# A change to a kernel

A Trainium2 kernel in raw Bass. Each change is traced through the code before it is run; then its result is given, and at the end why.

## The inputs

The reference program's inputs, by name, type and shape:

~~~text
x: float32 [512, 768]
src: int32 [8704]
dst: int32 [8704]
edge_type_3: int32 [8704]
edge_type_4: int32 [8704]
L0_gnn_W1: float32 [768, 6144]
L0_gnn_a_src1: float32 [8, 768]
L0_gnn_a_dst1: float32 [8, 768]
L0_gnn_b1: float32 [6144]
L0_gnn_W2: float32 [6144, 768]
L0_gnn_a_src2: float32 [1, 768]
L0_gnn_a_dst2: float32 [1, 768]
L0_gnn_b2: float32 [768]
L1_gnn_W1: float32 [3, 768, 768]
L1_gnn_q1: float32 [768, 4]
L1_gnn_k1: float32 [768, 4]
L1_gnn_b1: float32 [768]
L1_gnn_W2: float32 [3, 768, 768]
L1_gnn_q2: float32 [768, 1]
L1_gnn_k2: float32 [768, 1]
L1_gnn_b2: float32 [768]
L2_gnn_W1: float32 [4, 768, 768]
L2_gnn_root1: float32 [768, 768]
L2_gnn_b1: float32 [768]
L2_gnn_W2: float32 [4, 768, 768]
L2_gnn_root2: float32 [768, 768]
L2_gnn_b2: float32 [768]
L2_gnn_W3: float32 [4, 768, 768]
L2_gnn_root3: float32 [768, 768]
L2_gnn_b3: float32 [768]
L3_gnn_W1: float32 [768, 768]
L3_gnn_b1: float32 [768]
L3_gnn_W2: float32 [768, 768]
L3_gnn_b2: float32 [768]
~~~

## The kernel

This version passes the check below. Parts that the changes do not touch are left out, as marked.

~~~python
from contextlib import ExitStack
import concourse.bass as bass
import numpy as np
from concourse import mybir
F32 = mybir.dt.float32
F32R = mybir.dt.float32r
BF16 = mybir.dt.bfloat16
F16 = mybir.dt.float16
I16 = mybir.dt.int16
I32 = mybir.dt.int32
ALU = mybir.AluOpType
ACT = mybir.ActivationFunctionType
P = 128
N = 512
D = 768
E = 8704
NB = N // P
KB = D // P
HW = D // 2
HEADS0 = 8
HEADS1 = 4
REL3 = 3
REL4 = 4
# ... lines 24 to 38 left out
    early = ctx.enter_context(nc.sbuf_tensor("early", [P, NB * D + 8 * HW], F32))
# ... lines 40 to 53 left out
WT_PIECES = 2 * 3
# ... lines 55 to 63 left out
def count_and_weigh(nc, shared, x, weights, attn1, bias_rows, counts, masks, flag):
    edges, wkq, hidden_bias = shared["edges"], shared["wkq"], shared["hidden_bias"]
    with ExitStack() as ctx:
        def sb(name, shape, dt):
            return ctx.enter_context(nc.sbuf_tensor(name, shape, dt))
        def sem(name):
            return ctx.enter_context(nc.semaphore(name))
# ... lines 71 to 78 left out
        early, raw_in, res_in = shared["early"]
# ... lines 80 to 102 left out
        ps = ctx.enter_context(nc.psum_tensor("count_ps", [P, 2, NB, N], F32))
# ... lines 104 to 188 left out
        def _(pool):
# ... lines 190 to 195 left out
            for group in range(last):
# ... lines 197 to 204 left out
                else:
                    nc.gpsimd.tensor_tensor(packed[:, slot], packed[:, slot], whole[:, slot], ALU.subtract).then_inc(summed, 1)
                    pool.wait_ge(unpacked, group)
                    nc.gpsimd.tensor_tensor(sum_b[:, pair % 2], sum_b[:, pair % 2], whole[:, slot], ALU.add).then_inc(summed, 1)
                    steps += 2
                    pool.wait_ge(summed, steps)
                    nc.gpsimd.tensor_tensor(sum_a[:, pair % 2], sum_a[:, pair % 2], packed[:, slot],
                                            ALU.add).then_inc(unpacked, 1)
                if g == per_pair - 1:
                    pool.wait_ge(scaled, pair + 1)
                    if pair == 0:
                        nc.gpsimd.tensor_tensor(total[:], sum_a[:, 0], sum_b[:, 0], ALU.add).then_inc(total_done, 1)
                    else:
                        pool.wait_ge(total_done, 1)
                        nc.gpsimd.tensor_tensor(total[:], total[:], sum_a[:, 1], ALU.add).then_inc(summed, 1)
                        steps += 1
                        pool.wait_ge(summed, steps)
                        nc.gpsimd.tensor_tensor(total[:], total[:], sum_b[:, 1], ALU.add).then_inc(total_done, 1)
        @block.scalar
        def _(act):
            def copy(dst, src, bias=0.0, scale=1.0):
                return nc.scalar.activation(dst, src, ACT.Copy, bias=bias, scale=scale)
# ... lines 227 to 279 left out
        def _(dve):
# ... lines 281 to 301 left out
            def round_group(group):
# ... lines 303 to 307 left out
                nc.vector.tensor_scalar(sum_b[:, pair % 2] if g == 0 else whole[:, group % 2], packed[:, group % 2],
                                        ROUND, -ROUND, ALU.add, ALU.add).then_inc(rounded, 1)
# ... lines 310 to 325 left out
            for m in range(NB):
                dve.wait_ge(tile_read, NB * last + m + 1)
                nc.vector.tensor_scalar(whole[:, slot, m], packed[:, slot, m], ROUND, -ROUND, ALU.add, ALU.add).then_inc(last_whole, 1)
# ... lines 329 to 332 left out
            for m in range(NB):
                dve.wait_ge(last_part, m + 1)
                nc.vector.tensor_tensor(sum_a[:, 0, m], sum_a[:, 0, m], packed[:, slot, m], ALU.add).then_inc(last_a, 1)
            for m in range(NB):
                nc.vector.tensor_tensor(sum_b[:, 0, m], sum_b[:, 0, m], whole[:, slot, m], ALU.add).then_inc(last_b, 1)
# ... lines 338 to 468 left out
def graph_layers(nc, shared, x, weights, attn0, attn1, attn2, bias_cols, bias_rows, counts, masks, flag, kept, out):
# ... lines 470 to 472 left out
    with ExitStack() as ctx:
        def sb(name, shape, dt):
            return ctx.enter_context(nc.sbuf_tensor(name, shape, dt))
        def sem(name):
            return ctx.enter_context(nc.semaphore(name))
        with nc.sbuf_tensor("last_raw", [P, WT_PIECES, 2, HW], F32) as last_raw:
            pass
        cols_x = sb("cols_x", [P, 2, KB, N], F32R)
        with nc.sbuf_tensor("second_resid", [P, 2, KB * N], F32) as second_resid:
            pass
        wide = [sb("wide0", [P, 2, KB * N], F32R)]
        with nc.sbuf_tensor("first_resid", [P, 2, KB * N], F32) as first_resid:
            pass
        wide += [sb(f"wide{i}", [P, 2, KB * N], F32R) for i in (1, 2)]
        prob = sb("prob", [P, 2, NB, N], F32R)
        w_pair = sb("w_pair", [P, 2, 2, KB, HW], F32R)
        early, raw_in, res_in = shared["early"]
        stored, last_stored = shared["stores"]
# ... lines 491 to 496 stand in the diff
        r_den = sb("r_den", [P, N], F32)
        den_cols = sb("den_cols", [P, N // TURN_BLOCK], F32)
        alpha = sb("alpha", [P, N], F32R)
        ident = shared["ident"]
        ones = sb("ones", [P, P], F32R)
        sel = sb("sel", [P, 3 * 8], F32R)
        pick = sb("pick", [4, 2], F32R)
        b_cols = sb("b_cols", [P, HEADS0 * KB + KB], F32)
        al_part = sb("al_part", [P, 8, NB], F32)
        al = sb("al", [P, 2, 2, NB], F32)
# ... lines 507 to 524 left out
        rows = [wide[i][:].rearrange("p a (m f) -> p a m f", m=NB) for i in range(3)]
# ... lines 526 to 529 left out
        cols_y = [wide[i][:].rearrange("p a (k n) -> p a k n", k=KB) for i in (2, 1)]
        prob_sets = [prob, cols_x]
        count16 = [multi[:, 1024 * r:1024 * (r + 1)].bitcast(I16).rearrange("p (m n) -> p m n", m=NB) for r in range(3)]
        vec = multi[:, 1024:1024 + 2 * D].rearrange("p (a f) -> p a f", a=2)
        vec4 = multi[:].rearrange("p (a f) -> p a f", a=NB)
        resid = multi[:].rearrange("p (m f) -> p m f", m=NB)
        scale_bc = multi[:, 1024:].rearrange("p (r n) -> p r n", r=REL4)
        y_tiles = [yt[:, 0], yt[:, 1], multi[:, 2560:2560 + N]]
# ... lines 538 to 541 left out
        uv_sets2 = [(r_den[:], v_bc[:]), (acc_flat[:, 2 * D:2 * D + N], acc_flat[:, 2 * D + N:2 * D + 2 * N])]
        y_ring1 = [yt[:, 0], yt[:, 1], acc_flat[:, 2 * N:3 * N]]
        y_ring = [yt[:, 0], yt[:, 1], hv.rearrange("p a n -> p (a n)")[:, 0:N]]
        cnt16 = mask[:].bitcast(I16)
        kq_cols = shared["kq_cols"]
        wt_raw = acc_flat.rearrange("p (i a f) -> p i a f", i=4, a=2)
# ... lines 548 to 553 stand in the diff
        yt_row = yt[:].rearrange("p a n -> p (a n)")[:, 0:D]
        b_row = yt[:].rearrange("p a n -> p (a n)")[:, 0:D]
        xt_row = xt[:].rearrange("p a n -> p (a n)")[:, 0:D]
        ps = ctx.enter_context(nc.psum_tensor("ps", [P, 8, N], F32))
# ... lines 558 to 561 left out
        tile_copied = sem("tile_copied")
        rows_ready = sem("rows_ready")
# ... lines 564 to 566 left out
        agg_read = sem("agg_read")
        misc_done = sem("misc_done")
        kc_ready = sem("kc_ready")
# ... lines 570 to 575 stand in the diff
        max_done = sem("max_done")
        b_used = sem("b_used")
        diag_added = sem("diag_added")
# ... lines 579 to 582 left out
        x_mid = sem("x_mid")
# ... lines 584 to 597 left out
        wk_done = sem("late_done")
        wk_hi = sem("late_row_hi")
# ... lines 600 to 609 left out
        cnt_lo = sem("cnt_lo")
# ... lines 611 to 640 left out
        def _(sp):
# ... lines 642 to 652 left out
            sp.dma_start(vec, attn0[0:1].partition_broadcast(P)).then_inc(vec_in, 16)
# ... lines 654 to 675 left out
        def _(pool):
# ... lines 677 to 696 left out
            def relation_low(first_tile, first_pass, ahead=None):
                for r in range(REL3):
                    for u in range(8):
# ... lines 700 to 703 left out
                        pool.wait_ge(tile_copied, first_tile + 8 * r + u + 1)
                        low_of(rows[r][:, 1, m, part], hv[:, m % 2], rows[r][:, 0, m, part]).then_inc(rows_low, 1)
# ... lines 706 to 713 left out
            for i, (h, s, c) in enumerate(items):
# ... lines 715 to 719 left out
                if c is None:
                    low_of(prob[:, 1, s % 4, :], y_ring1[i % 3], prob[:, 0, s % 4, :]).then_inc(x_lo, 1)
# ... lines 722 to 724 left out
                else:
                    f, part = PIECES[2 * h + c]
                    low_of(cols_x[part, 1, f, :], y_ring1[i % 3][part], cols_x[part, 0, f, :]).then_inc(x_lo, 1)
# ... lines 728 to 733 left out
            for i in range(8):
                m, part = i // 2, slice(i % 2 * HW, (i % 2 + 1) * HW)
                pool.wait_ge(acc_scaled, i + 1)
                nc.gpsimd.tensor_tensor(acc[:, m, part], acc[:, m, part], resid1[:, m, part], ALU.add).then_inc(resid_added, 1)
# ... lines 738 to 741 left out
        def _(pe):
            def product(j, m, left, free, value, turned=None, ready=None):
                if free is not None:
                    pe.wait_ge(free, value)
                for k in range(KB):
                    if turned is not None and m == 0:
                        pe.wait_ge(turn_lo, turned + k + 1)
                    if ready is not None:
                        pe.wait_ge(ready[0], ready[1] + k + 1)
                    if m == 0 and k % 2 == 0:
                        pe.wait_ge(w_low, j * 3 + (k // 2 + 1))
                    for a, b in ((0, 0), (0, 1), (1, 0)):
                        mm = nc.tensor.matmul(ps[:, m, 0:HW], left[:, a, k, m * P:(m + 1) * P], w_pair[:, slot_of[0], b, k, :],
                                              start=(k == 0 and a + b == 0), stop=(k == KB - 1 and a == 1))
                mm.then_inc(prod_done, 1)
# ... lines 757 to 765 left out
            def spread_source():
                nc.tensor.matmul(ps[:, 7, :], ones[0:2, :], q_rows[0:2, :], start=True, stop=True).then_inc(misc_done, 1)
# ... lines 768 to 805 left out
            def late_weights():
                for g in range(WT_GROUPS + 1):
                    if g == 1:
                        pe.wait_ge(rows_ready, 14)
# ... lines 810 to 813 left out
            def turn_late_weights():
                pe.wait_ge(rows_ready, 16)
# ... lines 816 to 822 left out
            def head(h, parity, j_rows, j_out, with_next, with_last):
                if with_next:
                    for u in range(8):
                        n, m = u // 4, u % 4
                        slot_of[0] = n
# ... lines 828 to 836 stand in the diff
                                pe.wait_ge(rd_done, h)
                            turn_source()
                        elif u == (1 if with_last else 2):
                            pe.wait_ge(q_ready, h * 2 + 1)
                            if with_last:
# ... lines 842 to 849 left out
                if with_last:
                    out_product(h - 1, j_out, tile_copied if with_next else None, None if with_next else h)
                else:
# ... lines 853 to 861 stand in the diff
                pe.wait_ge(rows_ready, h * 8 + 8)
                for f in range(KB):
                    if with_last or f >= 2:
                        pe.wait_ge(agg_read, h * 6 + (f - 1))
                    for s in range(NB):
                        for a, b in ((0, 0), (0, 1), (1, 0)):
                            mm = nc.tensor.matmul(ps[:, 4 + f % 2, :], rows[parity][:, a, s, f * P:(f + 1) * P], prob[:, b, s, :],
                                                  start=(s + a + b == 0), stop=(s == NB - 1 and a == 1))
                    mm.then_inc(agg_done, 1)
            def out_product(x_head, j, before, small_of=None):
                if before is tile_copied:
                    pe.wait_ge(x_lo, x_head * 10 + 10)
                for u in range(8):
# ... lines 875 to 881 stand in the diff
                    if small_of is not None:
                        h = small_of
# ... lines 884 to 895 left out
            for u in range(8):
                slot_of[0] = u // 4
                if u < 4:
                    product(0, u % 4, cols_x, None, 0, turned=0)
                else:
                    product(1, u % 4, cols_x, rows_ready, u % 4 + 1)
# ... lines 902 to 944 left out
            def row_sums(source, weights_of, x_base, first_sem, first_value, units, small=(), dotted=None, late=None):
                for s in range(NB):
# ... lines 947 to 953 left out
                    for m in range(NB):
                        if s == 0:
                            pe.wait_ge(first_sem, first_value + m)
                            if dotted is not None:
                                pe.wait_ge(rows_ready, dotted + m)
# ... lines 959 to 1086 left out
            pe.wait_ge(tile_copied, 86)
            rounds = REL3 * HEADS1
            for g in range(rounds):
# ... lines 1090 to 1096 left out
                elif h == 1 and r == 0:
                    pe.wait_ge(tile_copied, 88)
# ... lines 1099 to 1131 left out
            for r in range(REL3):
                for u in range(8):
                    n, m = u // 4, u % 4
                    slot_of[0] = n
                    if r or n:
                        pe.wait_ge(rows_ready, 64 + 8 * r + 4 * n - 4 + m + 1)
# ... lines 1138 to 1184 left out
            def edge_sums(number, cnt, back=None, scaled=cols_done, first_back=0):
                pe.wait_ge(cnt_lo, cnt)
                for f in range(KB):
                    t = number * KB + f
                    if t >= 2:
                        pe.wait_ge(y_done, t - 1)
                    if number < REL4 and f == 1:
                        pe.wait_ge(deg_read, number + 1)
# ... lines 1193 to 1197 left out
                    nc.tensor.matmul(bank, rows[0][:, 0, 0, f * P:(f + 1) * P], prob[:, 0, 0, :], start=True, stop=False)
                    with pe.If(many > 0):
                        for s in range(NB):
                            for a in range(2):
                                nc.tensor.matmul(bank, rows[0][:, a, s, f * P:(f + 1) * P], prob[:, 1, s, :], start=False, stop=False)
                    for s in range(NB):
                        for a in range(2):
                            if s + a:
                                mm = nc.tensor.matmul(bank, rows[0][:, a, s, f * P:(f + 1) * P], prob[:, 0, s, :],
                                                      start=False, stop=(s + a == NB))
                    mm.then_inc(edge_done, 1)
            def source_sums(number, cnt, split, banks):
                pe.wait_ge(cnt_lo, cnt)
                for s in range(NB):
                    pe.wait_ge(rows_split, split + s + 1)
                    for f in range(KB):
                        for a in range(2):
                            if s + a < NB:
                                nc.tensor.matmul(ps[:, banks[f], :], rows[0][:, a, s, f * P:(f + 1) * P], prob[:, 0, s, :],
                                                 start=(s + a == 0), stop=False, skip_group_check=True)
                for f in range(KB):
                    bank = ps[:, banks[f], :]
                    with pe.If(many > 0):
                        for s in range(NB):
                            for a in range(2):
                                nc.tensor.matmul(bank, rows[0][:, a, s, f * P:(f + 1) * P], prob[:, 1, s, :],
# ... lines 1224 to 1239 stand in the diff
                    n, m = u // 4, u % 4
                    slot_of[0] = n
                    product(j + n, m, left, acc_added, added + 4 * n - 4 + m + 1, turned=turned if u == 0 else None,
# ... lines 1243 to 1261 left out
                        meanwhile[f]()
            added = 72
            pe.wait_ge(row_read, 32)
# ... lines 1265 to 1276 stand in the diff
            column_product(44, cols_x, True, False, KB * 2, meanwhile={2: first_degrees, 3: first_sums, 4: lambda: next_degrees(0)})
            for layer in range(3):
                for r in range(REL4):
# ... lines 1280 to 1283 left out
                    if r == 0:
                        left, turned = cols_x, KB * (2 + layer)
                    else:
                        pe.wait_ge(y_lo, KB * (4 * layer + r))
                        left, turned = cols_y[(r - 1) % 2], None
                    if layer < 2:
                        more = {KB - 2: lambda: next_degrees(r)} if layer == 0 and r + 1 < REL4 else {}
# ... lines 1291 to 1294 left out
                pe.wait_ge(y_lo, KB * (4 * layer + 4))
                if layer < 2:
# ... lines 1297 to 1303 stand in the diff
            pe.wait_ge(sd_ready, SD_BASE[2])
            pe.wait_ge(acc_added, added - 2)
            source_sums(12, 13, NB * 2, GCN_BANK)
            column_product(74, cols_y[0], True, True, back=(cols_scaled, 0), ready=KB * 12)
            edge_sums(13, 13, KB * 2, cols_scaled, KB * 2)
            layer_product(76, cols_y[0], added, ready=(y_lo, KB * 13))
        @block.scalar
        def _(act):
            def copy(dst, src):
                return nc.scalar.activation(dst, src, ACT.Copy)
# ... lines 1314 to 1319 left out
            def copy_tile(j, m, n, q, dst, first=False, lows=None, dots_done=None, direct=False):
                act.wait_ge(prod_done, j * 4 + (m + 1))
                if not first and not direct:
                    act.wait_ge(rows_ready, q - 1 if dots_done is None else dots_done)
                if lows is not None and lows > 1:
                    act.wait_ge(rows_low, lows - 1)
                if not direct:
                    copy(hv[:, m % 2], ps[:, m, 0:HW])
                copy(dst[:, 0, m, n * HW:(n + 1) * HW], ps[:, m, 0:HW]).then_inc(tile_copied, 1)
# ... lines 1329 to 1348 left out
            def high(w, y, dst, part=slice(0, P)):
                act.wait_ge(x_mid, w + 1)
                copy(dst, y[part]).then_inc(x_hi, 1)
            def turn(count):
                for f in range(KB):
                    act.wait_ge(turn_done, count + f + 1)
                    copy(cols_x[:, 0, f, :], ps[:, 4 + f % 4, :]).then_inc(turn_hi, 1)
# ... lines 1356 to 1361 left out
                    copy(wt_cols[g % 2], ps[:, 4 + g % 2, :]).then_inc(wt_copied, 1)
            def head(h, parity, j_rows, j_out, with_next, with_last):
# ... lines 1364 to 1370 stand in the diff
                            if not with_last:
                                split_high(j_rows + 1, 1)
                        elif u == 3:
                            split_high(j_rows + 2, 0)
# ... lines 1375 to 1378 left out
                    if with_last:
                        split_high(j_rows + 3, 1)
                    else:
                        copy_weights(0, 4)
                    act.wait_ge(rows_ready, h * 8 + 16)
                    act.dma_start(vec, attn0[bass.ds(h + 2, 1)].partition_broadcast(P)).then_inc(vec_in, 16)
# ... lines 1385 to 1388 left out
                for s in range(NB + 1):
                    if not with_last:
                        copy_weights(4 + s, 5 + s)
                    if s < NB:
# ... lines 1393 to 1398 stand in the diff
                    split_high(j_out + 3, 1)
                else:
                    split_high(j_rows + 3, 1)
# ... lines 1402 to 1407 left out
                for f in range(KB + 1):
                    if f < KB:
                        elu_exponential(h * 10 + (4 + f), f % 2, y_tiles[f % 3], b_cols[:, bass.ds(h * KB + f, 1)])
                    if f >= 1:
                        high(h * 10 + (4 + f - 1), y_tiles[(f - 1) % 3], cols_y[0][:, 0, f - 1, :])
            for u in range(8):
                copy_tile(u // 4, u % 4, u // 4, u, rows[0], direct=True)
                if u == 3:
                    split_high(2, 0)
            act.wait_ge(rows_ready, 8)
            act.dma_start(vec, attn0[1:2].partition_broadcast(P)).then_inc(vec_in, 16)
# ... lines 1419 to 1424 left out
            act.wait_ge(agg_done, KB * HEADS0)
# ... lines 1426 to 1428 left out
            for m in range(NB):
                act.wait_ge(acc_added, 64 + NB + m + 1)
                copy(rows[0][:, 0, m, :], acc[:, m, :]).then_inc(rows_top, 1)
# ... lines 1432 to 1437 left out
            for s in range(NB + 1):
# ... lines 1439 to 1444 left out
                if s == 2:
                    act.wait_ge(wk_done, 2)
                    copy(hv_rows[0:8, :], ps[0:8, 0:2, :].rearrange("p b n -> p (b n)")[:, 0:D]).then_inc(wk_hi, 1)
# ... lines 1448 to 1525 left out
            for r in range(REL3):
                for u in range(8):
# ... lines 1528 to 1535 left out
                    copy_tile(38 + 2 * r + n, m, n, 88 + 8 * r + u, rows[r], first=True, lows=24 + 8 * r + u)
# ... lines 1537 to 1548 left out
            act.wait_ge(rows_ready, 88)
# ... lines 1550 to 1563 left out
            act.dma_start(cnt16, counts[0]).then_inc(cnt_in, 16)
            def count_high(number):
                act.wait_ge(cnt_in, 16 * (4 + number))
                if number > 1:
                    act.wait_ge(edge_done, KB * (number - 1))
                else:
                    act.wait_ge(row_done, 32)
# ... lines 1571 to 1576 stand in the diff
                m, part = i // 2, slice(i % 2 * HW, (i % 2 + 1) * HW)
                nc.scalar.activation(acc[:, m, part], acc[:, m, part], ACT.Copy, scale=mx1[:, 1, 0, m:m + 1]).then_inc(acc_scaled, 1)
            def source_high(m):
                act.wait_ge(acc_ready, NB + m + 1)
                copy(rows[0][:, 0, m, :], acc[:, m, :]).then_inc(rows_high, 1)
# ... lines 1582 to 1590 left out
            def edge_high(number, dst):
                for f in range(KB):
                    t = number * KB + f
                    act.wait_ge(y_done, t + 1)
                    copy(dst[:, 0, f, :], xt[:, f % 2]).then_inc(y_hi, 1)
            def rows_back(count):
                f = count % KB
                act.wait_ge(back_done, count + 1)
                copy(rows[0][:, 0, :, f * P:(f + 1) * P], ps[:, SUM_BANK[f], :].rearrange("p (m n) -> p m n", m=NB)).then_inc(back_hi, 1)
            def finish_columns(i, j, next_weights, keep_columns):
                for f in range(KB + 1):
                    if f < KB:
                        act.wait_ge(prod_done, 4 * j + (f + 1 + (f + 1) // 3))
                        bias = hidden_bias[:, i, f:f + 1]
                        if keep_columns:
                            nc.scalar.activation(cols_x[:, 0, f, :], ps[:, SUM_BANK[f], :], ACT.Relu, bias=bias).then_inc(turn_hi, 1)
# ... lines 1607 to 1612 left out
            for layer in range(3):
# ... lines 1614 to 1617 left out
                for r in range(REL4):
# ... lines 1619 to 1622 left out
                    elif layer == 2:
# ... lines 1624 to 1626 left out
                        act.wait_ge(diag_added, 1)
# ... lines 1628 to 1641 left out
            for m in range(NB):
                block_root(2, m)
                act.wait_ge(acc_ready, 2 * NB + m + 1)
                nc.scalar.activation(rows[0][:, 0, m, :], acc[:, m, :], ACT.Copy, scale=zc[:, 1, m:m + 1]).then_inc(rows_high, 1)
# ... lines 1646 to 1660 left out
        def _(dve):
# ... lines 1662 to 1669 left out
            def sub(dst, a, b):
                return nc.vector.tensor_tensor(dst, a, b, ALU.subtract)
            def add(dst, a, b):
                return nc.vector.tensor_tensor(dst, a, b, ALU.add)
            def copy(dst, src):
                return nc.vector.tensor_copy(dst, src)
# ... lines 1676 to 1678 left out
            def f32(ap):
                return ap.bitcast(F32)
            def turn(count):
                for f in range(KB):
                    dve.wait_ge(turn_hi, count + f + 1)
                    sub(cols_x[:, 1, f, :], ps[:, 4 + f % 4, :], f32(cols_x[:, 0, f, :])).then_inc(turn_lo, 1)
            def split_tile(q, m, n, dst, dots, dotted=None, direct=False):
                dve.wait_ge(tile_copied, q + 1)
                if dotted is not None:
                    dve.wait_ge(rows_ready, dotted)
                elif not (isinstance(q, int) and q == 0):
                    dve.wait_ge(rows_ready, q)
# ... lines 1691 to 1694 left out
                for v, (vector, total) in enumerate(dots):
# ... lines 1696 to 1701 left out
                    ins.then_inc(rows_ready, 1) if v == len(dots) - 1 else mark(ins)
            def source_columns(term, scaled=None, h=0):
# ... lines 1704 to 1709 left out
                sub(low_part, term, high).then_inc(kc_ready, 1)
# ... lines 1711 to 1736 left out
            def exponent(w, slot, source, u, v, first=False):
                if not first:
                    dve.wait_ge(x_mid, w - 1)
                nc.vector.scalar_tensor_tensor(xt[:, slot], u, source, v, ALU.add, ALU.max).then_inc(x_pre, 1)
            def weigh(w, slot, y, count, before=None):
# ... lines 1742 to 1744 left out
                nc.vector.scalar_tensor_tensor(y, xt[:, slot], 1.0, count, ALU.min, ALU.mult).then_inc(x_mid, 1)
            def low(w, y, dst, high, part=slice(0, P)):
                dve.wait_ge(x_hi, w + 1)
                sub(dst, y[part], f32(high)).then_inc(x_lo, 1)
            def elu_start(read, slot, y, bank, bias, before, part=slice(0, P)):
                dve.wait_ge(x_lo, before)
                nc.vector.tensor_tensor(y[part], bank[part], r_den[part], ALU.mult).then_inc(agg_read, 1)
                dve.wait_ge(agg_read, read + 1)
                nc.vector.tensor_scalar(xt[part, slot], y[part], bias, 0.0, ALU.add, ALU.min).then_inc(x_pre, 1)
            def elu_end(w, slot, y, part=slice(0, P)):
                dve.wait_ge(x_exp, w + 1)
                nc.vector.scalar_tensor_tensor(y[part], xt[part, slot], -1.0, y[part],
                                               ALU.add, ALU.max).then_inc(x_mid, 1)
# ... lines 1758 to 1764 left out
            def denominators(bank):
                mark(nc.vector.transpose(r_den[:], bank))
                wait_steps()
                invert_columns(r_den[:], EPS_SOFTMAX, ALU.add).then_inc(rd_done, 1)
# ... lines 1769 to 1774 left out
            mark(nc.vector.tensor_scalar(pick_f[:, 1:2], pick_f[:, 0:1], -1.0, 1.0, ALU.mult, ALU.add))
            wait_steps()
            mark(copy(ones[:], ones_f))
# ... lines 1778 to 1780 left out
            copy(pick[:], pick_f).then_inc(consts, 1)
            dve.wait_ge(consts, 3)
# ... lines 1783 to 1789 stand in the diff
                dve.wait_ge(prod_done, j * 4 + (u + 1))
                if into_first:
                    copy(acc[:, m, part], ps[:, m, 0:HW]).then_inc(acc_added, 1)
                else:
                    add(acc[:, m, part], acc[:, m, part], ps[:, m, 0:HW]).then_inc(acc_added, 1)
            def prob_slot(h, parity, s, with_last=True):
# ... lines 1796 to 1805 stand in the diff
                mark(add(mx[:], mx[:], target))
                leaky(mx[:])
                without_edges(mx[:])
                u_and_v(target, mx[:], uv[:, 0], uv[:, 1], [uvc_of[0][:, :, i] for i in range(4)]).then_inc(uv_ready, 1)
            def head(h, parity, j_rows, j_out, with_next, with_last):
                if with_next:
                    dve.wait_ge(vec_in, h * 16 + 32)
                    if with_last:
                        dve.wait_ge(x_lo, h * 10)
                    for u in range(8):
                        rows_tile(h + 1, 1 - parity, u)
                        if u == (2 if with_last else 3):
                            dve.wait_ge(rows_ready, h * 8 + 8 + (3 if with_last else 4))
                            small_uv(h, parity, first=not with_last)
                    dve.wait_ge(rows_ready, h * 8 + 16)
                    source_columns(al[:, 1 - parity, 0], (ks[:, 1 - parity, 0], ks[:, 1 - parity, 1]))
                else:
                    small_uv(h, parity)
                dve.wait_ge(misc_done, h * 5 + 4)
                dve.wait_ge(vb_ready, h + 1)
                for u in range(8):
                    if with_last:
                        product_tile(j_out, u)
                    if u < NB + 2:
                        prob_slot(h, parity, u, with_last)
                if not with_last:
                    dve.wait_ge(wk_hi, 1)
                    sub(wk_row[:, 1, :], ps[0:8, 0:2, :].rearrange("p b n -> p (b n)")[:, 0:D], f32(wk_row[:, 0, :])).then_inc(wk_lo, 1)
# ... lines 1834 to 1837 left out
                for s in range(KB + 2):
                    if s < KB:
                        dve.wait_ge(agg_done, h * 6 + (s + 1))
                        elu_start(h * 6 + s, s % 2, y_tiles[s % 3], ps[:, 4 + s % 2, :],
                                  b_cols[:, bass.ds(h * KB + s, 1)], h * 10 + (4 + max(s - 2, 0)))
                    if 1 <= s <= KB:
                        elu_end(h * 10 + (4 + s - 1), (s - 1) % 2, y_tiles[(s - 1) % 3])
                    if s >= 2:
                        low(h * 10 + (4 + s - 2), y_tiles[(s - 2) % 3], cols_y[0][:, 1, s - 2, :], cols_y[0][:, 0, s - 2, :])
# ... lines 1847 to 1849 left out
            dve.wait_ge(rows_ready, 8)
# ... lines 1851 to 1867 left out
            for u in range(8):
                product_tile(30, u)
                if u >= NB:
# ... lines 1871 to 1873 left out
                    for v in range(2):
                        mark(dot((xt_row, yt_row)[v], acc[:, m, :], vec[:, v], 0.0, al[:, 0, v, m:m + 1]))
            wait_steps()
            source_columns(al[:, 0, 0], (ks[:, 0, 0], ks[:, 0, 1]))
            def rows_rest(m):
                dve.wait_ge(rows_top, m + 1)
                sub(rows[0][:, 1, m, :], acc[:, m, :], f32(rows[0][:, 0, m, :])).then_inc(rows_split, 1)
# ... lines 1881 to 1889 left out
            def read_denominators(misc, first):
# ... lines 1891 to 1894 left out
                else:
                    add(zc[:, 0], zc[:, 0], bank).then_inc(den_read, 1)
            def add_bias_to_residual(layer, target=resid, bias=b_row):
                dve.wait_ge(res_in, 16 * (2 + layer))
                dve.wait_ge(b_in, 16 * B_ROW_AT[layer])
                for m in range(NB):
                    ins = add(target[:, m, :], target[:, m, :], bias)
                    ins.then_inc(b_used, 1) if m == NB - 1 else mark(ins)
                dve.wait_ge(b_used, B_ROW_AT[layer])
            def invert_denominators(reads):
                dve.wait_ge(den_read, reads)
                mark(nc.vector.tensor_scalar(zc[:, 0], zc[:, 0], EPS_SOFTMAX, None, ALU.add))
                wait_steps()
                mark(nc.vector.reciprocal(zc[:, 1], zc[:, 0]))
                wait_steps()
# ... lines 1910 to 1915 stand in the diff
                    mark(nc.vector.reciprocal(sd[:, 1, m:m + 1], sd[:, 0, m:m + 1]))
                    wait_steps()
                    nc.vector.tensor_scalar(acc[:, m, :], acc[:, m, :], stat[:, m, 0:1], sd[:, 1, m:m + 1],
                                            ALU.subtract, ALU.mult).then_inc(acc_ready, 1)
                for u in order or range(8):
# ... lines 1921 to 1925 left out
                    if n == 1:
# ... lines 1927 to 1929 left out
                        nc.vector.tensor_scalar(stat[:, m, 1:2], stat[:, m, 1:2], EPS_NORM, None, ALU.add).then_inc(var_ready, 1)
# ... lines 1931 to 1935 left out
            def attention_rows(u):
# ... lines 1937 to 1940 left out
                nc.vector.scalar_tensor_tensor(acc[:, m, part], ps[:, FIRST_BANK[i], 0:HW], zc[:, 1, m:m + 1], resid0[:, m, part],
                                               ALU.mult, ALU.add).then_inc(row_read, 1)
                dve.wait_ge(row_read, i + 1)
            def relation_rows(u):
# ... lines 1945 to 1949 left out
                nc.vector.scalar_tensor_tensor(acc[:, m, part], ps[:, LAST_BANK[i], 0:HW], zc[:, 1, m:m + 1], acc[:, m, part],
                                               ALU.mult, ALU.add).then_inc(row_read, 1)
# ... lines 1952 to 1981 left out
            sub(alpha[64:112, :], ps[0:48, 6, :], f32(alpha[0:48, :])).then_inc(alpha_lo, 1)
# ... lines 1983 to 2036 left out
            def product_dots(r, u):
                n, m = u // 4, u % 4
                part = slice(n * HW, (n + 1) * HW)
                dve.wait_ge(tile_copied, 88 + 8 * r + u + 1)
                dve.wait_ge(rows_ready, 64 + 8 * r + u)
                for v in range(2):
# ... lines 2043 to 2045 left out
                    ins.then_inc(rows_ready, 1) if v else mark(ins)
# ... lines 2047 to 2068 left out
            def read_rows(r, units):
                for u in units:
# ... lines 2071 to 2075 left out
                    else:
                        add(acc[:, m, part], acc[:, m, part], ps[:, m, 0:HW]).then_inc(row_read, 1)
            dve.wait_ge(vec_in, 160)
            for r in range(REL3):
                for u in range(8):
# ... lines 2081 to 2088 left out
                    if r and u == 4 - r:
                        dve.wait_ge(rows_ready, 64 + 8 * r + u + 1)
# ... lines 2091 to 2095 left out
                dve.wait_ge(rows_ready, 72 + 8 * r)
# ... lines 2097 to 2106 left out
            sub(mx1[:, 1, 0], mx1[:, 1, 0], mx[:]).then_inc(fade_in, 1)
# ... lines 2108 to 2122 left out
            block_norm(1, relation_rows, order=BLOCK_ORDER)
            turn(KB * 2)
            for m in range(NB):
# ... lines 2126 to 2131 stand in the diff
                    if f < KB:
                        dve.wait_ge(edge_done, t + 1)
                        if t >= 2:
                            dve.wait_ge(y_lo, t - 1)
                        nc.vector.tensor_tensor(xt[:, f % 2], ps[:, banks[f], :], scale, ALU.mult).then_inc(y_done, 1)
                    if f >= 1:
                        dve.wait_ge(y_hi, t)
                        sub(dst[:, 1, f - 1, :], xt[:, (f - 1) % 2], f32(dst[:, 0, f - 1, :])).then_inc(y_lo, 1)
            def rows_back(count):
# ... lines 2141 to 2143 left out
                sub(rows[0][:, 1, :, part], ps[:, SUM_BANK[f], :].rearrange("p (m n) -> p m n", m=NB),
                    f32(rows[0][:, 0, :, part])).then_inc(back_lo, 1)
            def finish_columns(i, keep_columns):
                for f in range(KB + 1):
                    if f < KB:
                        dve.wait_ge(cols_done, KB * i + f + 1)
                        if keep_columns:
                            sub(cols_x[:, 1, f, :], cols[:, f, :], f32(cols_x[:, 0, f, :])).then_inc(turn_lo, 1)
# ... lines 2152 to 2156 left out
            for layer in range(3):
                for r in range(REL4):
                    number = 4 * layer + r
# ... lines 2160 to 2162 left out
                        dve.wait_ge(deg_read, r + 1)
                        invert_columns(scale_bc[:, r], 1.0, ALU.max).then_inc(scale_ready, 1)
                        dve.wait_ge(scale_ready, r + 1)
# ... lines 2166 to 2177 stand in the diff
                                dve.wait_ge(acc_added, added)
                            product_tile(64 + 2 * r, u, into_first=r == 0)
                        added += 8
# ... lines 2181 to 2187 left out
            for m in range(NB):
                mark(add(acc[:, m, :], acc[:, m, :], resid[:, m, :]))
# ... lines 2190 to 2193 left out
            def scaled_rest(m):
                dve.wait_ge(rows_high, NB + m + 1)
                nc.vector.scalar_tensor_tensor(rows[0][:, 1, m, :], acc[:, m, :], zc[:, 1, m:m + 1], f32(rows[0][:, 0, m, :]),
# ... lines 2197 to 2200 left out
            def gcn_tile(u, onto):
# ... lines 2202 to 2204 left out
                add(acc[:, m, part], ps[:, m, 0:HW], onto[:, m, part]).then_inc(acc_added, 1)
                dve.wait_ge(acc_added, added + u + 1)
            edge_tiles(12, v_bc[:], cols_y[0], GCN_BANK)
            finish_columns(2, False)
            edge_tiles(13, v_bc[:], cols_y[0])
            add_bias_to_residual(3)
            block_norm(3, lambda u: gcn_tile(u, resid))
def kernel(**inputs):
# ... lines 2213 to 2215 left out
    first0 = a["L0_gnn_W1"].reshape(D, HEADS0, D)
    second0 = a["L0_gnn_W2"].reshape(HEADS0, D, D)
# ... lines 2218 to 2253 left out
~~~

## The check

Each version is built for the chip and then run in the instruction-level simulator with its race detector on. The run must end, and the outputs must be finite and agree with the reference within bounds. A version can fail by a data race, a semaphore race, a deadlock, NaN or inf, wrong values, a read of memory that it has not written, or a refusal by the build. The simulator fills memory that was never written with NaN and refuses most reads of bytes that still belong to an earlier tile.

## Change 1, to the kernel above

~~~diff
--- before.py
+++ after.py
@@ -491,6 +491,8 @@
         acc, w_raw, hv = split_early(early)
         multi = sb("multi", [P, NB * D], F32)
         mask = sb("edge_mask", [P, NB, N], BF16)
+        with nc.sbuf_tensor("den_pair", [P, 2, N], F32R) as den_pair:
+            pass
         xt = sb("xt", [P, 2, N], F32)
         yt = sb("yt", [P, 2, N], F32)
         v_bc = sb("v_bc", [P, N], F32)
@@ -548,6 +550,7 @@
         wt_cols = [r_den[:], multi[:, 2560:2560 + N]]
         wk_row = wide[2][0:8, :, 0:D]
         hv_rows = hv.rearrange("p a n -> p (a n)")
+        prob_sum = hv_rows[:, 0:N]
         ones_f = xt[:, 0, 0:P]
         pick_f = yt[0:4, 0, 0:2]
         sel_f = xt[:, 1, 0:24]
@@ -570,6 +573,10 @@
         uv_ready = sem("uv_ready")
         q_ready = sem("q_ready")
         vb_ready = sem("vb_ready")
+        den_sum = sem("den_sum")
+        den_hi = sem("den_hi")
+        den_lo = sem("den_lo")
+        deg_sum = sem("deg_sum")
         u_done = sem("u_done")
         v_done = sem("v_done")
         rd_done = sem("rd_done")
@@ -828,9 +835,9 @@
                         if n == 0:
                             if with_last:
                                 pe.wait_ge(acc_added, h * 8 + (m - 3))
-                            product(j_rows, m, cols_x, rows_ready if h < 2 else tile_copied, h * 8 + (4 + m + 1))
+                            product(j_rows, m, cols_x, rows_ready, h * 8 + (4 + m + 1))
                         else:
-                            product(j_rows + 1, m, cols_x, tile_copied if with_last else rows_ready, h * 8 + (8 + m + 1))
+                            product(j_rows + 1, m, cols_x, rows_ready, h * 8 + (8 + m + 1))
                         if u == (0 if with_last else 1):
                             pe.wait_ge(kc_ready, h + 1)
                             if with_last:
@@ -853,9 +860,9 @@
                     late_weights()
                 pe.wait_ge(x_lo, h * 10 + 4)
                 pe.wait_ge(vb_ready, h + 1)
-                for s in range(NB):
-                    for a in range(2):
-                        mm = nc.tensor.matmul(ps[:, 6, :], ones[:], prob[:, a, s, :], start=(s + a == 0), stop=(s + a == NB))
+                pe.wait_ge(den_lo, h + 1)
+                for a in range(2):
+                    mm = nc.tensor.matmul(ps[:, 6, :], ones[:], den_pair[:, a, :], start=(a == 0), stop=(a == 1))
                 mm.then_inc(misc_done, 1)
                 if not with_last:
                     turn_late_weights()
@@ -875,7 +882,7 @@
                     n, m = u // 4, u % 4
                     slot_of[0] = n
                     if n == 0 and before is tile_copied:
-                        product(j, m, cols_y[0], tile_copied, x_head * 8 + (16 + 4 + m + 1))
+                        product(j, m, cols_y[0], rows_ready, x_head * 8 + (16 + 4 + m + 1))
                     else:
                         product(j + n, m, cols_y[0], acc_added, x_head * 8 + (4 + m + 1 if n == 0 else 8 + m + 1),
                                 ready=(x_lo, x_head * 10 + 4) if u == 0 and before is not tile_copied else None)
@@ -1224,16 +1231,13 @@
                                                  start=False, stop=False, skip_group_check=True)
                     nc.tensor.matmul(bank, rows[0][:, 1, NB - 1, f * P:(f + 1) * P], prob[:, 0, NB - 1, :],
                                      start=False, stop=True, skip_group_check=True).then_inc(edge_done, 1)
-            def degrees(spread_only):
-                for s in range(NB):
-                    for a in range(2):
-                        mm = nc.tensor.matmul(ps[:, 5 if spread_only else 6, :], ones[:], prob[:, a, s, :], start=(s + a == 0), stop=(s + a == NB))
+            def degrees(i, spread_only):
+                pe.wait_ge(deg_sum, 3 * (i + 1))
+                mm = nc.tensor.matmul(ps[:, 5 if spread_only else 6, :], ones[:].bitcast(F32), r_den[:], start=True, stop=True)
                 if not spread_only:
                     for m in range(NB):
-                        for s in range(NB):
-                            for a in range(2):
-                                mm = nc.tensor.matmul(ps[:, 7, 2 * m:2 * m + 2], prob[:, a, s, m * P:(m + 1) * P], ones[:, 0:2],
-                                                      start=(s + a == 0), stop=(s + a == NB))
+                        mm = nc.tensor.matmul(ps[:, 7, 2 * m:2 * m + 2], r_den[:, m * P:(m + 1) * P], ones[:, 0:2].bitcast(F32),
+                                              start=True, stop=True)
                 mm.then_inc(misc_done, 1)
             def layer_product(j, left, added, turned=None, ready=None):
                 for u in range(8):
@@ -1265,12 +1269,10 @@
             pe.wait_ge(den_read, 4)
             turn(KB * 2, ready=NB)
             def next_degrees(r):
-                pe.wait_ge(cnt_lo, r + 2)
                 pe.wait_ge(y_done, KB * (r + 1))
-                degrees(True)
+                degrees(r + 1, True)
             def first_degrees():
-                pe.wait_ge(cnt_lo, 1)
-                degrees(True)
+                degrees(0, True)
             def first_sums():
                 pe.wait_ge(rows_split, NB * 2)
                 edge_sums(0, 1)
@@ -1297,7 +1299,7 @@
                     column_product(52 + 10 * layer, cols_y[1], False, True, back=(cols_done, KB * layer))
             pe.wait_ge(cnt_lo, 13)
             pe.wait_ge(scale_ready, REL4)
-            degrees(False)
+            degrees(REL4, False)
             layer_product(72, cols_y[1], added)
             added += 8
             pe.wait_ge(y_done, KB * 12)
@@ -1364,7 +1366,7 @@
                 if with_next:
                     for u in range(8):
                         n, m = u // 4, u % 4
-                        copy_tile(j_rows + n, m, n, h * 8 + (8 + u), rows[1 - parity], direct=not with_last)
+                        copy_tile(j_rows + n, m, n, h * 8 + (8 + u), rows[1 - parity], direct=True)
                         if u == (0 if with_last else 1):
                             copy_rows(h * 5 + 1, 2)
                         if u == 0:
@@ -1393,6 +1395,9 @@
                         exponential(h * 10 + s, s % 2, ks[:, parity, 1, s:s + 1])
                     if s >= 1:
                         high(h * 10 + (s - 1), y_tiles[(s - 1) % 2], prob[:, 0, s - 1, :])
+                    if s == NB:
+                        act.wait_ge(den_sum, 3 * h + 3)
+                        copy(den_pair[:, 0], prob_sum).then_inc(den_hi, 1)
                     if s == 3 and with_last:
                         split_high(j_out + 2, 0)
                 if with_last:
@@ -1571,6 +1576,8 @@
                 copy(prob[:, 0], cnt16).then_inc(cnt_hi, 1)
             def load_count(number, matrix):
                 act.wait_ge(cnt_lo, number)
+                if number <= REL4:
+                    act.wait_ge(deg_sum, 3 * number)
                 act.dma_start(cnt16, matrix).then_inc(cnt_in, 16)
             act.wait_ge(fade_scaled, 1)
             for i in range(8):
@@ -1783,7 +1790,7 @@
             dve.wait_ge(sel_done, 6)
             def rows_tile(x_head, parity, u):
                 split_tile(x_head * 8 + u, u % 4, u // 4, rows[parity],
-                           [(vec[:, v], al[:, parity, v]) for v in range(2)], direct=x_head < 2)
+                           [(vec[:, v], al[:, parity, v]) for v in range(2)], direct=True)
             def product_tile(j, u, into_first=False):
                 n, m = u // 4, u % 4
                 part = slice(n * HW, (n + 1) * HW)
@@ -1796,10 +1803,20 @@
                 if s < NB:
                     exponent(h * 10 + s, s % 2, ks[:, parity, 0, s:s + 1], ps[:, 7, :], v_bc[:], first=not with_last and s < 2)
                 if 1 <= s <= NB:
+                    if s >= 3 and h < HEADS0:
+                        dve.wait_ge(den_sum, 3 * h + (s - 2))
                     weigh(h * 10 + (s - 1), (s - 1) % 2, y_tiles[(s - 1) % 2], count16[0][:, s - 1, :],
                           before=None if not with_last and s <= 2 else h * 10 + (s - 2))
                 if s >= 2:
                     low(h * 10 + (s - 2), y_tiles[s % 2], prob[:, 1, s - 2, :], prob[:, 0, s - 2, :])
+                if 2 <= s <= NB and h < HEADS0:
+                    dve.wait_ge(x_mid, h * 10 + s)
+                    if s > 2:
+                        dve.wait_ge(den_sum, 3 * h + (s - 2))
+                    add(prob_sum, y_tiles[0] if s == 2 else prob_sum, y_tiles[(s - 1) % 2]).then_inc(den_sum, 1)
+                if s == NB + 1 and h < HEADS0:
+                    dve.wait_ge(den_hi, h + 1)
+                    sub(den_pair[:, 1], prob_sum, f32(den_pair[:, 0])).then_inc(den_lo, 1)
             def small_uv(h, parity, first=False):
                 target = al[:, parity, 1]
                 maxima(h * 5 + 2, mx, h + 1, None if first else h * 10)
@@ -1910,6 +1927,11 @@
             def count_low(number):
                 dve.wait_ge(cnt_hi, number)
                 sub(prob[:, 1], cnt16, f32(prob[:, 0])).then_inc(cnt_lo, 1)
+            def count_sum(i):
+                add(r_den[:], cnt16[:, 0, :], cnt16[:, 1, :]).then_inc(deg_sum, 1)
+                for s in range(2, NB):
+                    dve.wait_ge(deg_sum, 3 * i + s - 1)
+                    add(r_den[:], r_den[:], cnt16[:, s, :]).then_inc(deg_sum, 1)
             def block_norm(layer, tile, after=None, order=None):
                 def finish(m):
                     dve.wait_ge(sd_ready, SD_BASE[layer] + m + 1)
@@ -2126,6 +2148,7 @@
                 dve.wait_ge(rows_high, m + 1)
                 sub(rows[0][:, 1, m, :], acc[:, m, :], f32(rows[0][:, 0, m, :])).then_inc(rows_split, 1)
             count_low(1)
+            count_sum(0)
             def edge_tiles(number, scale, dst, banks=(4, 5) * 3):
                 for f in range(KB + 1):
                     t = number * KB + f
@@ -2166,12 +2189,16 @@
                     edge_tiles(number, scale_bc[:, r], cols_y[r % 2])
                     if number + 1 < 3 * REL4:
                         count_low(number + 2)
+                        if number + 1 < REL4:
+                            count_sum(number + 1)
                     else:
                         dve.wait_ge(cnt_in, 16 * 17)
                         for m in range(NB):
                             ins = add(cnt16[:, m, m * P:(m + 1) * P], cnt16[:, m, m * P:(m + 1) * P], ident[:])
                         ins.then_inc(diag_added, 1)
                         count_low(13)
+                        dve.wait_ge(diag_added, 1)
+                        count_sum(REL4)
                     if layer == 2:
                         for u in range(8):
                             if r:
~~~

### Trace

1. Hunks in order.
- 491: `den_pair`, [P, 2, N] F32R, is opened and closed just before `xt`.
- 550: `prob_sum` is `hv_rows[:, 0:N]`.
- 573: semaphores `den_sum`, `den_hi`, `den_lo`, `deg_sum`.
- 828 and 875: PE frees banks 0 to 3 on `rows_ready` instead of `tile_copied`.
- 853: bank 6 denominators take two matmuls on `den_pair`.
- 1224, 1265, 1297: `degrees(i, ...)` reads `r_den`, with two `cnt_lo` waits removed.
- 1364 and 1783: head tiles become `direct=True` on ACT and DVE.
- 1393: ACT copies `prob_sum` to `den_pair[:, 0]`.
- 1571: `load_count` waits on `deg_sum`.
- 1796: DVE sums the four weighted tiles and writes the low half.
- 1910, 2126, 2166: `count_sum` and its calls.

2. Does `den_pair` overlay live data? Its context closes before `xt = sb("xt", [P, 2, N], F32)`, and both take 4096 bytes per partition, so the two handles share bytes. The last use of `xt` as an exponent is weigh 3 at s=4. The third add comes after `dve.wait_ge(x_mid, h * 10 + s)` with s=4, so all four weighs are complete before `den_sum` reaches 3h+3. ACT waits for exactly that before writing slot 0, and DVE writes slot 1 after `den_hi`. No exponent is lost.

3. Who next overwrites `xt`? Among the printed lines it is `elu_start`, after `agg_done` h*6+1. That increment is on a PE matmul issued after both denominator matmuls. The Trainium skill says matmuls start and complete in program order, so the read of `den_pair` is over. The `xt_row` dot scratch after head 7 comes later still on DVE. Closed.

4. The sums by hand for h=0. At s=2, weigh 1 has filled y1, `x_mid` >= 2 holds, and y0+y1 goes to `prob_sum`, `den_sum`=1. At s=3, weigh 2 overwrites y0 only after `den_sum` >= 1; then y0 is added after `x_mid` >= 3, giving 2. At s=4, weigh 3 overwrites y1 only after `den_sum` >= 2; then y1 is added, giving 3. For h=7 the values are 22, 23, 24 and ACT waits 24. Each of the four tiles enters once.

5. Does the new handshake form a cycle? ACT at s=4 has already waited in `high` for weigh 3. DVE then runs low 2, needing an earlier ACT high, and the third add. ACT copies, and DVE at s=5 gets `x_hi` for low 3 and then `den_hi`. `product_tile` 4 and 5 already stood before those slots. Their weights are split before the ACT loop (`split_high(j_rows + 3, 1)`); the split at `j_out + 3` is for later products. PE waits `den_lo` h+1 after issuing its output products. No cycle.

6. Direct tiles: can PE overwrite a bank DVE is still reading? ACT now copies only the high half and posts `tile_copied`; DVE then works from PSUM (the direct branch is not printed) and posts `rows_ready` on the last dot. For h=3, the next head's n=1 tiles wait 33 to 36, matching tiles 0 to 3 of head 4. `out_product` with `x_head`=2 waits 37 to 40, matching its tiles 4 to 7. At n=0 of a head, old output tiles are covered by `acc_added` h*8+m-3, and the row tiles by `rows_ready`. The bank reuse is ordered.

7. Could these stronger waits deadlock through `small_uv`? With `with_last`, DVE stops after tile 2 for `misc_done` h*5+2. PE at u=6 needs tile 2, which is done; only u=7 needs tile 3. The printed `q_ready` wait is at u=1, so the matmul for the maxima appears to be issued there, well before u=7. The lines following it are left out. No cycle shows.

8. ACT no longer waits `rows_ready` q-1 in the heads. Does that let it spoil row tiles? It writes `rows[1 - parity]` after `prod_done`, and PE issues those products after the previous aggregation from that buffer. The removed wait guarded the alternating `hv` buffers, which direct mode does not write. The attention DMA still waits `rows_ready` h*8+16.

9. Is `prob_sum` free in `hv`? The direct heads no longer fill it. `y_tiles` uses yt and multi, and `y_ring1` avoids `hv`. The `hv_rows[0:8, :]` write is in the later attention, where `h < HEADS0` turns the sums off. Its earlier occupant in head 0 would be in omitted lines. Between heads, ACT's read is covered by `den_hi`, and DVE's by `den_lo` through PE's aggregation.

10. Is `h < HEADS0` sound if h is a register? The passing kernel already chose direct mode by `x_head < 2` and the PE wait by `h < 2`; a true answer for later heads would have mixed direct DVE reads with `tile_copied` gates. That points to integer heads, though the loop itself is left out.

11. Degree sums: `count_sum(i)` posts 3i+1, waits it, posts 3i+2, waits it, and posts 3i+3. For i=0, 1, 3, 4 PE waits 3, 6, 12, 15. The int16 count is added to F32 `r_den` on VectorE, whose arithmetic is fp32, so small counts are exact. The matmuls read F32 on both sides through the bitcast of `ones`, so no unrounded F32R operand appears.

12. Can `r_den` be overwritten while PE reads it? `count_sum(r + 1)` follows `dve.wait_ge(deg_read, r + 1)`, which needs the result of `degrees(r)`. `count_sum(REL4)` is a full eight relations after `degrees(3)`. The relation-phase use in `uv_sets2` precedes `block_norm(1)`. Any writers after `degrees(REL4, False)` would be in lines that are not printed.

13. Can the next load overwrite `cnt16` during a sum? `load_count(1)` waits 3 and `load_count(4)` waits 12. Loads from 5 on have no sum to protect. The matrix 13 loaded last remains, since `cnt_in` 16*17 is base 4 plus 13. For it, DVE waits `diag_added` 1, and `count_low(13)` has already waited for ACT's copy, which itself waited for the diagonal. The sums contain the diagonal as before.

14. The removed `cnt_lo` waits: `deg_sum` 3(r+2) is posted after `count_low(r + 2)`, so it implies the old bound, and `first_degrees` still follows the DVE `turn`. Bank 5 keeps its `y_done` gate. In bank 7 each two-column matmul starts a new group; the Trainium skill says start clears bits over the bank, not data, and every group ends in one matmul, so earlier columns survive.

15. Numerically, the denominator is an fp32 sum carried as high plus low, comparable to the former eight products.

16. No fault is found. The riskiest access is the `den_pair` overlay of `xt`, closed by the `x_mid` wait before and by `agg_done` after. What remains open is the early use of `hv` and some omitted scratch uses. The forecast is that the version passes.

Verdict before the run: it passes the check (chance of passing: 77 in 100).

### Result

The version passed the check. It also gave the right result on a Trainium2 chip.

## Why change 1 passed

A near version failed with a data race:

~~~text
RaceCondition: Single-core race (core 0)
WRITE(early) without proper synchronization with prior op WRITE(early) which is DVE instruction #1317, but this WRITE is only synchronized with DVE instructions through #1315.
Prior Instruction I-16409 : DVE TensorTensor wait:S[x_mid]>=82 out=[dt.float32@early_set+5376:[[6144, 128], [1, 512]]] in=[dt.float32@yt_set:[[1024, 128], [1, 512]], dt.float32@yt_set+512:[[1024, 128], [1, 512]]] op=AluOpType.add  update:S[den_sum]++1
[cut]
~~~

From that version to this one:

~~~diff
--- before.py
+++ after.py
@@ -1804,5 +1804,5 @@
                     exponent(h * 10 + s, s % 2, ks[:, parity, 0, s:s + 1], ps[:, 7, :], v_bc[:], first=not with_last and s < 2)
                 if 1 <= s <= NB:
-                    if s >= 3:
+                    if s >= 3 and h < HEADS0:
                         dve.wait_ge(den_sum, 3 * h + (s - 2))
                     weigh(h * 10 + (s - 1), (s - 1) % 2, y_tiles[(s - 1) % 2], count16[0][:, s - 1, :],
@@ -1810,10 +1810,10 @@
                 if s >= 2:
                     low(h * 10 + (s - 2), y_tiles[s % 2], prob[:, 1, s - 2, :], prob[:, 0, s - 2, :])
-                if 2 <= s <= NB:
+                if 2 <= s <= NB and h < HEADS0:
                     dve.wait_ge(x_mid, h * 10 + s)
                     if s > 2:
                         dve.wait_ge(den_sum, 3 * h + (s - 2))
                     add(prob_sum, y_tiles[0] if s == 2 else prob_sum, y_tiles[(s - 1) % 2]).then_inc(den_sum, 1)
-                if s == NB + 1:
+                if s == NB + 1 and h < HEADS0:
                     dve.wait_ge(den_hi, h + 1)
                     sub(den_pair[:, 1], prob_sum, f32(den_pair[:, 0])).then_inc(den_lo, 1)
~~~

The sums could most easily have broken outside the eight heads. `prob_slot` is also used by the later attention. In the near version's message, `wait:S[x_mid]>=82` equals `h * 10 + s` with h=8 and s=2. The instruction is the first `add(prob_sum, ...)`, writing all 128 partitions of `early` from element 5376.

That is the start of `hv`, the bytes of `prob_sum` and `hv_rows`. The second write is cut from the message. Likely it is ACT's `copy(hv_rows[0:8, :], ...)` at s=2, which waits `wk_done` 2 and carries no printed wait on `den_sum`. It was ordered with DVE only through #1315, and the add is #1317.

The line that prevents this is `if 2 <= s <= NB and h < HEADS0:`. At h=8 no sum is written. The same test on the `den_sum` wait before `weigh` and on the `den_hi` block removes waits of 25, 26 and 9. With the sums off, the first two could not be met. The printed ACT copy that posts `den_hi` stands only in `head`, so 9 would likely not be met either (not run).

The deciding rule, that a later write to bytes which a DVE instruction wrote needs proper synchronization with that instruction, comes from the message. The overlap comes from the code.

The trace in hindsight. The deciding step is 9: it placed `prob_sum` in `hv`, found the later `hv_rows[0:8, :]` write, and closed it with `h < HEADS0`. The near version's message bears this out. 

Step 16 named the `den_pair` overlay of `xt` as the riskiest access, while the near version failed in `hv`. Steps 7, 9, 10 and 12 rested partly on left-out lines: the maxima matmul, the earlier occupant of `hv`, the head loop, and the other users of `r_den`. The pass settles for the checker that the test is true for heads 0 to 7, since otherwise ACT's wait on `den_sum` would go unmet, and that the left-out users raise no race.

To carry over. When a helper shared by several phases gains a write to scratch bytes, run it with the arguments of every caller, and check who else writes those bytes and who posts the new semaphores in each phase.
